# A change to a kernel

A Trainium2 kernel in raw Bass. Each change is traced through the code before it is run; then its result is given, and at the end why.

## The inputs

From the reference program:

~~~python
kernel_name = 'mk_vit_tower_postln_d1_tok_img768_r4_d5e3ba'
~~~

The reference program's inputs, by name, type and shape:

~~~text
x: float32 [64, 3, 96, 96]
L0_tok_W: float32 [192, 768]
L0_tok_b: float32 [192]
L0_attn_w_qkv: float32 [192, 576]
L0_attn_w_proj: float32 [192, 192]
L0_attn_b_proj: float32 [192]
L0_attn_temperature: float32 [12, 1, 1]
L0_ffn_input_ids: int32 [1, 512]
L0_ffn_gate_w: float32 [192, 8]
L0_ffn_gate_bias: float32 [8]
L0_ffn_w1: float32 [8, 192, 768]
L0_ffn_w2: float32 [8, 768, 192]
L0_ffn_w3: float32 [8, 192, 768]
L0_ffn_w1s: float32 [192, 768]
L0_ffn_w2s: float32 [768, 192]
L0_ffn_w3s: float32 [192, 768]
~~~

## The kernel

This version passes the check below. Parts that the changes do not touch are left out, as marked.

~~~python
from contextlib import ExitStack
import numpy as np
import concourse.bass as bass
from concourse import mybir
ALU = mybir.AluOpType
ACT = mybir.ActivationFunctionType
AX = mybir.AxisListType
F32 = mybir.dt.float32
F16 = mybir.dt.float16
I32 = mybir.dt.int32
IMAGES, CHAN, SIDE, PATCH = 64, 3, 96, 16
GRID = SIDE // PATCH
# ... lines 13 to 15 left out
C = 192
# ... lines 17 to 23 left out
G = 8
GT = G * N
GROUPS = IMAGES // G
TM = 96
GTILES = GT // TM
E, I = 8, 768
IC = I // 128
XT = 128
SHT = TOKENS // XT
# ... lines 33 to 41 left out
C2 = C - C1
UPW = 2 * I
DNW = IC * C
STW = 2 * UPW + DNW
TAIL, MAIN, DOWN = 0, UPW, 2 * UPW
MAIN_LO, DOWN_LO = STW, STW + UPW
WF = STW + UPW + DNW
# ... lines 49 to 52 left out
NSC = 5
# ... lines 54 to 62 left out
    return out, at
PAR, PAR_W = _columns([
    ("wtok", KI * C), ("wq", 2 * 2 * RT), ("wk", 2 * 2 * RT), ("wv", 2 * C), ("wproj", 2 * C),
    ("btok", 2), ("bproj", 2), ("wgate", 2 * E), ("temp", TRIPLES), ("gbias", E)])
CON, CON_W = _columns([
    ("ident", 128), ("before", XT), ("eye", N), ("qmask", HH), ("omask", HH), ("rank8", E),
    ("rowid", SHT), ("padid", 1), ("steps", SHT), ("tileno", RTILES), ("upto", E * E), ("below", E * E)])
def build_program(nc, xT, params, consts, w_all, out, xbuf, dbuf, ybuf, rbuf):
    ctx = ExitStack()
    def sb(name, shape, dt=F32):
        return ctx.enter_context(nc.sbuf_tensor(name, shape, dt))
    def sem(name):
        return ctx.enter_context(nc.semaphore(name))
# ... lines 76 to 81 stand in the diff
        wstat = sb("wstat", [128, 4])
        wscale = sb("wscale", [128, 1])
        rscale = sb("rscale", [128, E + 1])
        shc = sb("shc", [128, NSC])
        tile_w = sb("tile_w", [1, RTILES], I32)
        sct = sb("sct", [128, NSC, RTILES])
        ones = sb("ones", [128, 128])
        mhalf = sb("mhalf", [128, 3 * E])
        phalf = sb("phalf", [TM, GTILES * E])
        rl = sb("rl", [TM, 12, GTILES * E])
        rtop = sb("rtop", [TM, 2, GTILES])
        rout = sb("rout", [TM, GTILES, 3, E])
        ones16 = sb("ones16", [128, XT], F16)
        before16 = sb("before16", [128, XT], F16)
        both = sb("both", [128, SHT * E], F16)
# ... lines 97 to 129 left out
        S, PT = [A["S0"], A["S1"]], [A["PT0"], A["PT1"]]
# ... lines 131 to 142 left out
        hhT = over("kT", 2 * C, (2, IC, XT), F16)
        h1 = over("vv", 0, (SHT, HW))
        h1_id = over("vv", 0, (SHT * HW,)).bitcast(I32).rearrange("p (k n) -> p k n", n=HW)[:, :, ROW_ID]
        acc = over("vv", SHT * HW, (SHT, C))
        assert a_at["vv"] == B_FROM and 2 * C + IC * XT <= a_at["vv"] - a_at["kT"]
        assert 2 * WF == SHT * 2 * C * 2
        fin = view(W16[:, WF:3 * WF].bitcast(F32), (SHT, 2, C))
        SE = SHT * E
        def routing(at, *shape):
            return view(par[:, at:at + int(np.prod(shape))], shape)
        R3 = routing(0, SHT, 3, E)
        own_at = 3 * SE
        small_at = 9 * SE
# ... lines 156 to 162 stand in the diff
        def K(name):
            a, b = CON[name]
            return con[:, a:b]
        wtok = P("wtok").rearrange("p (c n) -> p c n", c=KI)
        wq = P("wq").rearrange("p (c t n) -> p c t n", c=2, t=2)
        wk = P("wk").rearrange("p (c t n) -> p c t n", c=2, t=2)
        wv = P("wv").rearrange("p (c n) -> p c n", c=2)
        wproj = P("wproj").rearrange("p (t n) -> p t n", t=2)
        wgate = P("wgate").rearrange("p (c n) -> p c n", c=2)
        ident = K("ident")
        s_par = sem("params_in")
        s_xin = sem("group_in")
        s_zero = sem("zeroed")
# ... lines 176 to 196 left out
        s_pj = sem("proj_done")
        s_var = sem("var_ready")
        s_rstd = sem("rstd_ready")
        s_h1 = sem("h1_ready")
        s_h1o = sem("h1_out")
        s_hTd = sem("h1T_done")
        s_h1T = sem("h1T_ready")
        s_lg = sem("logits_done")
        s_lgr = sem("logits_ready")
        s_ntemp = sem("temperature_mask")
        s_st = sem("stats_ready")
        s_ag = sem("mean_var_ready")
# ... lines 209 to 214 stand in the diff
        s_ws = sem("weights_scale")
        s_whi = sem("weights_hi")
        s_wlo = sem("weights_lo")
        s_ra = sem("softplus_act")
        s_rg = sem("choice_chain")
        s_rs = sem("sqrt_ready")
        s_rc = sem("choice_ready")
        s_rco = sem("choice_out")
        s_rlast = sem("last_choice_out")
        s_rin = sem("choices_in")
        s_route = sem("routing_chain")
        s_both = sem("both_choices")
# ... lines 227 to 244 left out
        s_yd = sem("y_done")
        s_y = sem("y_read")
        s_yo = [sem(f"y_out{i}") for i in range(2)]
        s_shc = sem("shared_scales")
# ... lines 249 to 262 left out
        def wait_apart(eng, signal, count):
            count = count if isinstance(count, int) else eng.compute_val(count)
            eng.wait_ge(s_par, 32)
            eng.wait_ge(signal, count)
# ... lines 267 to 281 left out
        ZPART = RTILES // (GROUPS - 2)
        BATCHES = [(0, 6), (6, 12), (12, 18)]
        LATE = SHT - 2
        NORMS = [(0, 6), (6, 12), (12, LATE), (LATE, SHT)]
        RUNS = [(0, 0, 9), (0, 9, SHT), (1, 0, 9), (1, 9, SHT)]
        FIN_AT = SH1 + RTILES + 5
        EMBED_AFTER = (2, 5, 8, 11, 13, 15)
        COUNT_AT = 3
        WEIGHTS_AT = COUNT_AT + 2
        STRAIGHT = SH1
        block = ctx.enter_context(nc.Block())
        @block.sync
# ... lines 294 to 305 stand in the diff
                             ).then_inc(s_zfill, 16)
            def store_group(g):
                sp.wait_ge(s_h1, g * GTILES + GTILES)
                sp.dma_start(xbuf[bass.ds(g * GT, GT), :].rearrange("(t p) n -> p t n", p=TM),
                             h1g).then_inc(s_h1o, 16)
            def store_choice(g):
                sp.wait_ge(s_rc, g + 1)
                sp.dma_start(rbuf[bass.ds(g * GT, GT), :].rearrange("(t p) n -> p t n", p=TM),
                             rout[:, :, :, :].rearrange("p t w e -> p t (w e)")).then_inc(s_rco, 16)
            sp.dma_start(par[:, :], params).then_inc(s_par, 16)
            load_group(0)
# ... lines 317 to 341 stand in the diff
            def load_x(row, b):
                for at, a, n in ((0, 0, C1), (C1, C1, C2), (C, C1, C2)):
                    sp.dma_start(xt[:, b, at:at + n], xbuf[bass.ds(row, XT), a:a + n]).then_inc(s_xl[b], 16)
            def load_slots(t, b):
                sp.dma_start(xt[:, b, 0:C], dbuf[bass.ds(t * XT, XT), 0:C]).then_inc(s_xl[b], 16)
                sp.dma_start(xt[:, b, C:2 * C1], dbuf[bass.ds(t * XT, XT), C1:C]).then_inc(s_xl[b], 16)
                sp.dma_start(slot[:, bass.ds(t, 1), :], dbuf[bass.ds(t * XT, XT), C:HW]
                             .rearrange("p (o n) -> p o n", o=1)).then_inc(s_xl[b], 16)
            sp.wait_ge(s_tok, 2 * GROUPS)
# ... lines 351 to 357 stand in the diff
                             ).then_inc(s_h1in[q], 16)
            sp.wait_ge(s_xd, 1)
            load_x(2 * XT, 0)
            store_group(GROUPS - 1)
# ... lines 362 to 369 stand in the diff
            load_h1(0)
            sp.wait_ge(s_xd, 3)
            load_x(4 * XT, 0)
            load_h1(1)
            sp.wait_ge(s_xd, 4)
            load_x(5 * XT, 1)
            load_h1(2)
            def next_x(skipped):
                def body(n, b):
                    sp.wait_ge(s_xd, n - 1)
                    load_x((n - skipped) * XT, b)
                return body
# ... lines 382 to 408 left out
        def _(pe):
            def embed(g, mt):
# ... lines 411 to 415 left out
                def chunk(c):
                    if c == 0:
                        wait()
                    m = pe.matmul(bank[mt][0:HC, 0:GT], wtok[:, c, mt * HC:(mt + 1) * HC], xin[:, c, :],
# ... lines 420 to 423 left out
            def project(g, x):
                if x == 0:
                    pe.wait_ge(s_hT, g * 2 + 2)
                elif not first(g):
                    pe.wait_ge(s_sm, g * 2)
                w, b0 = ((wq, 0), (wk, 6))[x]
                for tp in range(2):
                    for c in range(2):
                        m = pe.matmul(bank[b0 + tp][0:RT, 0:GT], w[0:HC, c, tp, :], hT[:, c, :, 0:N],
                                      start=(c == 0), stop=(c == 1))
                    m.then_inc(s_qk, 1)
            def values(g):
                pe.wait_ge(s_q, g * 2 + 2)
                for half in range(2):
                    for pair in range(2):
                        at = half * 4 + pair * 2
                        for c in range(2):
                            st = hT[:, c, at:at + 2, :].rearrange("p r m -> p (r m)")
                            m = pe.matmul(bank[half][:, pair * C:(pair + 1) * C], st, wv[0:HC, c, :],
                                          start=(c == 0), stop=(c == 1))
                    m.then_inc(s_vd, 1)
            def scores(g, h, between=None):
                if h == 0:
                    pe.wait_ge(s_q, g * 2 + 2)
                    pe.wait_ge(s_k, g * 2 + 2)
                n = 0
                for tp in range(2):
                    for b in range(4):
                        for j in range(2):
                            im, at = h * 4 + b, (tp * 4 + b) * N
                            m = pe.matmul(bank[4 + 2 * h + j][0:ROWS, at:at + N],
                                          qblk[64 * j:64 * j + 48, tp, im, :],
                                          kT[64 * j:64 * j + 48, tp, im * N:(im + 1) * N], start=True, stop=True)
                            n += 1
# ... lines 458 to 464 stand in the diff
                wait_apart(pe, s_pn, g * 2 + h + 1)
                for pair in range(2):
                    for j in range(2):
                        for tp in range(2):
                            at = ((j * 2 + tp) * 2 + pair) * 2
                            src = S[h][:, at:at + 2, :].rearrange("p r m -> p (r m)")
                            m = pe.transpose(bank[2 + pair][:, (tp * 2 + j) * ROWS:(tp * 2 + j + 1) * ROWS],
                                             src, ident[0:ROWS, 0:ROWS])
                    m.then_inc(s_T, 1)
            def heads(g, h):
                pe.wait_ge(s_v, g * 2 + 2)
                if h == 1:
# ... lines 477 to 480 left out
                for r in range(2):
                    for tp in range(2):
                        for pair in range(2):
                            for j in range(2):
# ... lines 485 to 487 left out
                                m = pe.matmul(bank[4 + r][64 * j:64 * j + wide, at:at + ROWS],
# ... lines 489 to 492 left out
            def proj(g):
                pe.wait_ge(s_oT, g * 4 + 4)
                pe.wait_ge(s_h0b, g + 1)
                for t in range(GTILES):
                    o = bank[6 + t // 2][0:TM, (t % 2) * C:(t % 2 + 1) * C]
# ... lines 498 to 504 left out
            def router_T(g, b0=2):
                pe.wait_ge(s_h1, g * GTILES + GTILES)
                for t in range(GTILES):
                    for c in range(2):
                        at = ((t % 2) * 2 + c) * TM
                        m = pe.transpose(bank[b0 + t // 2][0:HC, at:at + TM],
# ... lines 511 to 513 left out
            def router(g, b0=2):
                pe.wait_ge(s_h1T, g * 2 + 2)
                for t in range(GTILES):
                    for c in range(2):
                        m = pe.matmul(bank[b0 + 1][0:TM, 400 + t * E:400 + (t + 1) * E], h1T[:, t, c, :],
                                      wgate[0:HC, c, :], start=(c == 0), stop=(c == 1))
                m.then_inc(s_lg, 1)
            def weights_sum(e, o):
                pe.wait_ge(s_wm, e * 2 + 2)
                for part in range(2):
                    m = pe.matmul(o, ones[:, :], wsq[:, part:part + 1], start=(part == 0), stop=(part == 1),
                                  skip_group_check=True)
                m.then_inc(s_wM, 1)
            def counts(i):
                pe.wait_ge(s_both, 1)
                pe.wait_ge(s_xT, i + 2)
                o = bank[7][:, 2 * XT:2 * XT + SE + E]
# ... lines 531 to 539 left out
            def X(i, b):
# ... lines 541 to 543 left out
                if isinstance(i, int) and i == COUNT_AT + 2:
                    pe.wait_ge(s_cntr, 1)
                for c in range(2):
                    m = pe.transpose(bank[7][:, c * XT:(c + 1) * XT], xt[:, b, c * C1:(c + 1) * C1], ident)
                m.then_inc(s_xd, 1)
            def U(i, b, off):
                pe.wait_ge(s_xT, i + 1)
                for n in range(2):
                    for k in range(2):
                        if not first(i):
                            pe.wait_ge(s_sg if k == 0 else s_up, i * 2 + n - 1)
                        col = k * I + n * (I // 2)
                        parts = ((0, 0, MAIN), (0, 0, MAIN_LO), (1, 0, MAIN), (0, 1, TAIL), (1, 1, TAIL))
                        for z, (lo, tail, at) in enumerate(parts):
                            m = pe.matmul(bank[2 * k + n][:, 0:I // 2], xT16[:, b, lo, tail, :],
                                          W16[:, bass.ds(off + at + col, I // 2)],
                                          start=(z == 0), stop=(z == len(parts) - 1))
                        m.then_inc(s_ud, 1)
            def H(i):
                for q in range(2):
                    pe.wait_ge(s_h, i * 2 + q + 1)
                    for c in range(3):
# ... lines 566 to 577 stand in the diff
                                      start=(ic == 0 and z == 0), stop=(ic == IC - 1 and z == 2))
                m.then_inc(s_yd, 1)
            def shared(i):
# ... lines 581 to 587 stand in the diff
                    X(i + 1, 1 - b)
# ... lines 589 to 595 stand in the diff
                put = embed(0, mt)
                for c in range(KI):
# ... lines 598 to 603 stand in the diff
                if not start:
                    router_T(g - 1)
                scores(g, 1, None if last else embed(g + 1, 1))
                if not start:
                    router(g - 1)
                    pe.wait_ge(s_lgr, g)
                probsT(g, 0)
                if not last:
                    project(g + 1, 0)
                heads(g, 0)
                probsT(g, 1)
                if not last:
                    project(g + 1, 1)
                heads(g, 1)
                if not last:
                    values(g + 1)
                    pe.wait_ge(s_k, g * 2 + 4)
                else:
                    X(0, 0)
                    pe.wait_ge(s_xT, 1)
                proj(g)
            group(0, start=True)
            with pe.Fori(1, GROUPS - 1) as g:
                group(g)
            group(GROUPS - 1, last=True)
            U(0, 0, 0)
            router_T(GROUPS - 1, 4)
            X(1, 1)
# ... lines 632 to 638 stand in the diff
            step(SH1, 0, shared, expert_of)
            tiles_from(pe, SH1 + 1, SH2, lambda i, b: step(i, b, expert_of, expert_of))
            step(SH2, SH2 % 2, expert_of, shared)
            tiles_from(pe, SH2 + 1, ALLT - 1, lambda i, b: step(i, b, shared, shared))
            step(ALLT - 1, (ALLT - 1) % 2, shared, shared, more=False)
            H(ALLT - 1)
            D(ALLT - 1, 0)
        @block.scalar
        def _(act):
            AC = nc.scalar
            def hT_out(g):
                if not first(g):
                    act.wait_ge(s_h0b, g)
                for mt in range(2):
                    act.wait_ge(s_tok, g * 2 + mt + 1)
                    AC.activation(hT[:, mt, :, 0:N], bank[mt][0:HC, 0:GT].rearrange("p (b n) -> p b n", b=G),
                                  ACT.Identity, bias=P("btok")[0:HC, mt:mt + 1]).then_inc(s_hT, 1)
            def k_out(g):
                for tp in range(2):
                    act.wait_ge(s_qk, g * 4 + 3 + tp)
                    AC.copy(kT[:, tp, :], bank[6 + tp][0:RT, 0:GT]).then_inc(s_k, 1)
            def v_out(g):
                for half in range(2):
                    act.wait_ge(s_vd, g * 2 + half + 1)
                    AC.copy(vv[:, half * 2:half * 2 + 2, :],
                            bank[half][:, 0:2 * C].rearrange("p (a n) -> p a n", a=2)).then_inc(s_v, 1)
            def exps(g, h):
                act.wait_ge(s_sub, g * 2 + h + 1)
                AC.activation(S[h][:, :, 0:N], S[h][:, :, 0:N], ACT.Exp).then_inc(s_ex, 1)
            def probsT_out(g, h):
                for pair in range(2):
                    act.wait_ge(s_T, g * 4 + h * 2 + pair + 1)
                    AC.copy(PT[h][:, pair, :], bank[2 + pair][:, 0:TRIPLES * ROWS]).then_inc(s_PT, 1)
            def h1T_out(g, b0=2):
                act.wait_ge(s_hTd, g * 2 + 1)
                AC.copy(h1T[:, 0:2, :, :], bank[b0][0:HC, 0:4 * TM]
                        .rearrange("p (t c n) -> p t c n", t=2, c=2)).then_inc(s_h1T, 1)
                act.wait_ge(s_hTd, g * 2 + 2)
                AC.copy(h1T[:, 2, :, :], bank[b0 + 1][0:HC, 0:2 * TM]
                        .rearrange("p (c n) -> p c n", c=2)).then_inc(s_h1T, 1)
            def logits_out(g, b0=2):
                act.wait_ge(s_lg, g + 1)
                if not first(g):
                    act.wait_ge(s_rc, g)
                src = bank[b0 + 1][0:TM, 400:400 + GTILES * E]
                AC.activation(rl[:, 1, :], src, ACT.Abs).then_inc(s_ra, 1)
                AC.copy(rl[:, 0, :], src).then_inc(s_lgr, 1)
                act.wait_ge(s_ra, g * 3 + 1)
                AC.activation(rl[:, 2, :], rl[:, 1, :], ACT.Exp, scale=-1.0).then_inc(s_ra, 1)
# ... lines 688 to 709 stand in the diff
                    logits_out(g - 1)
                exps(g, 1)
# ... lines 712 to 723 stand in the diff
                return sct[:, c, bass.ds(i - SH1, 1)]
            def x_hi(i, b):
                act.wait_ge(s_xd, i + 1)
                AC.activation(xT16[:, b, 0, :, :], bank[7][:, 0:2 * XT].rearrange("p (c n) -> p c n", c=2),
                              ACT.Copy, scale=XS).then_inc(s_xh, 1)
            def silu(i, col):
                for n in range(2):
                    if not first(i):
                        act.wait_ge(s_h, i * 2 + n - 1)
                    wait_apart(act, s_ud, i * 4 + 2 * n + 1)
                    AC.activation(sg[:, n * (I // 2):(n + 1) * (I // 2)], bank[n][:, 0:I // 2], ACT.Silu,
                                  scale=col).then_inc(s_sg, 1)
            def h_hi(i, col):
                for q in range(2):
                    wait_apart(act, s_hd, i * 2 + q + 1)
                    AC.activation(hhT[:, 0, q * 3:q * 3 + 3, :], bank[4 + q][:, 0:3 * XT]
                                  .rearrange("p (c n) -> p c n", c=3), ACT.Copy, scale=col).then_inc(s_hhi, 1)
            def y_out(i, b, reused=True):
# ... lines 742 to 744 left out
                wait_apart(act, s_yd, i + 1)
                AC.activation(yy[:, b, :], bank[6][:, 0:C], ACT.Copy,
                              scale=slot_ys[:, bass.ds(i - SH1, 1)]).then_inc(s_y, 1)
            def final_norm(q):
                lo, hi = NORMS[q]
                act.wait_ge(s_fnm, q + 1)
                for k in range(lo, hi):
                    m = AC.activation(acc[:, k, :], acc[:, k, :], ACT.Identity, scale=frs[:, k:k + 1],
                                      bias=fnm[:, k:k + 1])
                m.then_inc(s_fn, 1)
            def step(i, b, prev, cur, more=True):
                h_hi(i - 1, scale(i - 1, H_S) if prev else shc[:, H_S:H_S + 1])
                if more:
                    x_hi(i + 1, 1 - b)
# ... lines 759 to 768 stand in the diff
                group(g)
            group(GROUPS - 1, last=True)
            x_hi(0, 0)
            act.wait_ge(s_shc, 1)
            silu(0, shc[:, SILU_S:SILU_S + 1])
            h1T_out(GROUPS - 1, 4)
            x_hi(1, 1)
            logits_out(GROUPS - 1, 4)
            h_hi(0, shc[:, H_S:H_S + 1])
            softplus_ln(GROUPS - 1)
# ... lines 779 to 788 stand in the diff
            for i in (SH1 + 1, SH1 + 2):
                step(i, i % 2, True, True)
                y_out(i - 1, (i - 1) % 2, reused=False)
            def routed(i, b):
                step(i, b, True, True)
                y_out(i - 1, 1 - b)
            tiles_from(act, SH1 + 3, SH2, routed)
            step(SH2, SH2 % 2, True, False)
            y_out(SH2 - 1, (SH2 - 1) % 2)
            tiles_from(act, SH2 + 1, ALLT - 1, lambda i, b: step(i, b, False, False))
            step(ALLT - 1, (ALLT - 1) % 2, False, False, more=False)
            h_hi(ALLT - 1, shc[:, H_S:H_S + 1])
# ... lines 801 to 803 left out
        def _(dve):
            V = nc.vector
            def q_out(g):
                for tp in range(2):
                    dve.wait_ge(s_qk, g * 4 + 1 + tp)
                    src = bank[tp][0:RT, 0:GT].rearrange("p (b o n) -> p b o n", b=G, o=1).to_broadcast([RT, G, HH, N])
# ... lines 810 to 812 left out
            def mask_max(g, h):
                dve.wait_ge(s_S, g * 2 + h + 1)
                s = S[h][:, :, 0:N]
                for j in range(2):
                    m = V.tensor_tensor(S[h][:, j * 8:j * 8 + 8, 0:N].rearrange("p (t b) m -> p t b m", t=2),
                                        bank[4 + 2 * h + j][0:ROWS, 0:8 * N].rearrange("p (t b m) -> p t b m", t=2, b=4),
# ... lines 819 to 831 left out
            def heads_out(g, h, between=lambda: None):
                for r in range(2):
                    dve.wait_ge(s_O, g * 4 + h * 2 + r + 1)
                for k in range(HH):
                    for r in range(2):
                        src = bank[4 + r][0:RT, 0:4 * ROWS].rearrange("p (t a x) -> p t a x", t=2, a=2)[:, :, :, k * N:(k + 1) * N]
# ... lines 838 to 847 left out
            def norm(g, between):
                for t in range(GTILES):
                    dve.wait_ge(s_pj, g * GTILES + min(2 * (t // 2) + 2, GTILES))
                    V.bn_stats(stats[:, t, :], bank[6 + t // 2][0:TM, (t % 2) * C:(t % 2 + 1) * C]).then_inc(s_st, 1)
# ... lines 852 to 863 left out
                for t in range(GTILES):
                    V.tensor_scalar(h1g[:, t, :], bank[6 + t // 2][0:TM, (t % 2) * C:(t % 2 + 1) * C],
                                    mv[:, t, 0:1], rstd[:, t:t + 1], ALU.subtract, ALU.mult).then_inc(s_h1, 1)
            def choice(g):
# ... lines 868 to 870 left out
                def step(ins):
                    n[0] += 1
                    ins.then_inc(s_rg, 1)
# ... lines 874 to 930 left out
                        m.then_inc(s_rc, 1)
                assert n[0] == ROUTE_G
            def weights_scale(e, total):
                dve.wait_ge(s_wM, e + 1)
                V.tensor_scalar(wstat[:, 0:1], total, 2.0 ** -120, None, ALU.max).then_inc(s_wst, 1)
                dve.wait_ge(s_wst, e * 4 + 1)
                V.tensor_scalar(wstat[:, 1:2].bitcast(I32), wstat[:, 0:1].bitcast(I32), 1, 0x3F800000,
                                ALU.logical_shift_right, ALU.bitwise_and).then_inc(s_wst, 1)
                dve.wait_ge(s_wst, e * 4 + 2)
                V.tensor_scalar(wstat[:, 2:3], wstat[:, 1:2], 2.0 ** 64, None, ALU.mult).then_inc(s_wst, 1)
                dve.wait_ge(s_wst, e * 4 + 3)
                V.tensor_copy(rscale[:, bass.ds(e, 1)], wstat[:, 2:3])
# ... lines 943 to 957 stand in the diff
                V.tensor_scalar(cols(CLIP_HI), q, LIMIT * XS * WS, None, ALU.mult)
                V.tensor_scalar(cols(CLIP_LO), q, -LIMIT * XS * WS, None, ALU.mult)
                V.tensor_scalar(cols(H_S), r, HS / (XS * WS), None, ALU.mult)
                V.tensor_scalar(cols(Y_S), r, 1.0 / (HS * WS), None, ALU.mult).then_inc(done, 1)
            def group(g, start=False, last=False):
                steps = iter(()) if start else choice(g - 1)
                def between(count=1):
# ... lines 965 to 982 stand in the diff
                    x_lo(0, 0)
                norm(g, between)
                between(ROUTE_G)
            def scale(i, c):
                return sct[:, c, bass.ds(i - SH1, 1)]
            def x_lo(i, b):
                dve.wait_ge(s_xh, i + 1)
                V.scalar_tensor_tensor(out=xT16[:, b, 1, :, :], in0=bank[7][:, 0:2 * XT].rearrange("p (c n) -> p c n", c=2),
                                       scalar=XS, in1=xT16[:, b, 0, :, :], op0=ALU.mult, op1=ALU.subtract).then_inc(s_xT, 1)
            def h_lo(i, col):
                for q in range(2):
                    dve.wait_ge(s_hhi, i * 2 + q + 1)
                    V.scalar_tensor_tensor(out=hhT[:, 1, q * 3:q * 3 + 3, :], in0=bank[4 + q][:, 0:3 * XT]
# ... lines 996 to 998 left out
            def up_h(i, hi, lo):
                for n in range(2):
                    part = slice(n * (I // 2), (n + 1) * (I // 2))
                    dve.wait_ge(s_ud, i * 4 + 2 * n + 2)
                    V.tensor_scalar(up[:, part], bank[2 + n][:, 0:I // 2], hi, lo, ALU.min, ALU.max).then_inc(s_up, 1)
# ... lines 1004 to 1009 left out
            def y_add(i, t):
                dve.wait_ge(s_yd, i + 1)
                V.scalar_tensor_tensor(out=acc[:, bass.ds(t, 1), :].rearrange("p o n -> p (o n)"), in0=bank[6][:, 0:C],
                                       scalar=shc[:, Y_S:Y_S + 1],
                                       in1=h1[:, bass.ds(t, 1), 0:C].rearrange("p o n -> p (o n)"),
                                       op0=ALU.mult, op1=ALU.add).then_inc(s_y, 1)
            def step(i, b, prev, cur, more=True, aside=None):
                h_lo(i - 1, scale(i - 1, H_S) if prev else shc[:, H_S:H_S + 1])
                if more:
                    x_lo(i + 1, 1 - b)
                if aside:
                    aside()
                if cur:
                    up_h(i, scale(i, CLIP_HI), scale(i, CLIP_LO))
                else:
                    up_h(i, shc[:, CLIP_HI:CLIP_HI + 1], shc[:, CLIP_LO:CLIP_LO + 1])
            dve.wait_ge(s_par, 32)
            V.tensor_copy(before16[:, :], K("before"))
            V.tensor_scalar(ntemp, P("temp")[0:ROWS], -1.0, None, ALU.mult).then_inc(s_ntemp, 1)
            dve.wait_ge(s_ntemp, 1)
            for tp in range(2):
                for j in range(2):
                    t = 2 * tp + j
                    V.tensor_scalar(tmask[:, j, tp, :], K("eye")[0:ROWS], ntemp[:, t:t + 1], 1.0,
                                    ALU.mult, ALU.add).then_inc(s_ntemp, 1)
# ... lines 1035 to 1042 stand in the diff
            n = [0]
            def link(ins, wait=True):
                n[0] += 1
                ins.then_inc(s_route, 1)
                if wait:
                    dve.wait_ge(s_route, n[0])
            flat = lambda i: routing(3 * SE + i * SE, SE)
            cube = lambda i: routing(3 * SE + i * SE, SHT, E)
            over_k = lambda v: v.rearrange("p (o e) -> p o e", o=1).to_broadcast([XT, SHT, E])
            chosen = [R3[:, :, c, :] for c in range(2)]
            score = R3[:, :, 2, :]
            ends, nt, base = (routing(small_at + i * E, E) for i in range(3))
            posf = [routing(small_at + 3 * E + i * SHT, SHT) for i in range(2)]
# ... lines 1056 to 1059 left out
            def positions():
                dve.wait_ge(s_cnt, 1)
                rows = routing(3 * SE, SHT + 1, E)
                V.tensor_copy(rows.rearrange("p k e -> p (k e)"), bank[7][:, 2 * XT:2 * XT + SE + E]).then_inc(s_cntr, 1)
                dve.wait_ge(s_cntr, 1)
                count = rows[:, SHT, :]
                ge, sq = cube(2).rearrange("p k e -> p (k e)").rearrange("p (e s) -> p e s", e=E), routing(3 * SE + 3 * SE, E, E)
                link(V.tensor_tensor(ge, count.rearrange("p (e o) -> p e o", o=1).to_broadcast([XT, E, SHT]),
# ... lines 1068 to 1080 left out
            def tile_tables():
# ... lines 1082 to 1092 left out
                link(V.tensor_scalar(r[0:1], idx[0:1], float(WF), float(WF), ALU.mult, ALU.add))
# ... lines 1094 to 1100 left out
                scale_columns(lambda c: sct[:, c, :], r, q, s_pos)
# ... lines 1102 to 1113 left out
            CLIPS = shc[:, CLIP_HI:CLIP_HI + 1], shc[:, CLIP_LO:CLIP_LO + 1]
            up_h(0, *CLIPS)
            x_lo(1, 1)
            steps = choice(GROUPS - 1)
            def choose(count):
                for _ in range(count):
                    next(steps, None)
            step(1, 1, False, False, aside=lambda: choose(ROUTE_GS))
            dve.wait_ge(s_h1in[0], 16)
            y_add(0, 0)
            step(2, 0, False, False, aside=lambda: choose(ROUTE_G))
            y_add(1, 1)
            for i in range(3, STRAIGHT):
                if i == 6:
                    for q in (1, 2):
                        dve.wait_ge(s_h1in[q], 16)
                step(i, i % 2, False, False)
                if i == COUNT_AT:
# ... lines 1132 to 1146 stand in the diff
                y_add(i - 1, i - 1)
            tiles_from(dve, STRAIGHT, SH1, shared)
            dve.wait_ge(s_pos, 2)
            step(SH1, 0, False, True)
            y_add(SH1 - 1, SH1 - 1)
            tiles_from(dve, SH1 + 1, SH2, lambda i, b: step(i, b, True, True))
            def finish(q):
                lo, hi = NORMS[q]
                rows = acc[:, lo:hi, :]
                if hi < SHT:
                    dve.wait_ge(s_y01, q + 1)
                    V.tensor_tensor(rows, rows, fin[:, lo:hi, 0, :], ALU.add).then_inc(s_fa, 1)
                    dve.wait_ge(s_fa, q + 1)
# ... lines 1160 to 1180 left out
            for i in range(SH2, ALLT):
                step(i, i % 2, i == SH2, False, more=(i < ALLT - 1))
                if i > SH2:
                    if i - 1 - RTILES == LATE:
                        dve.wait_ge(s_hy, 1)
                    y_add(i - 1, i - 1 - RTILES)
                if i == ALLT - 1:
                    finish(0)
            h_lo(ALLT - 1, shc[:, H_S:H_S + 1])
            finish(1)
            mean_rstd(0)
            y_add(ALLT - 1, SHT - 1)
# ... lines 1193 to 1198 left out
        def _(pool):
# ... lines 1200 to 1230 left out
            def group(g, start=False, last=False):
                normalise(g, 0)
                normalise(g, 1)
                if not start:
                    scores_sqrt(g - 1)
                pool.wait_ge(s_var, g + 1)
                PO.tensor_tensor(rstd, veps, mhalf[0:TM, 0:GTILES], ALU.pow).then_inc(s_rstd, 1)
                if not last:
                    h0b_out(g + 1)
            h0b_out(0)
            group(0, start=True)
            group(1)
            with pool.Fori(2, GROUPS - 1) as g:
                group(g)
            group(GROUPS - 1, last=True)
            scores_sqrt(GROUPS - 1)
            pool.wait_ge(s_rc, GROUPS)
            PO.dma_start(rbuf[(GROUPS - 1) * GT:TOKENS, :].rearrange("(t p) n -> p t n", p=TM),
                         rout[:, :, :, :].rearrange("p t w e -> p t (w e)")).then_inc(s_rlast, 16)
            pool.wait_ge(s_rlast, 16)
            pool.wait_ge(s_rco, 16 * (GROUPS - 1))
            pool.wait_ge(s_pj, GROUPS * GTILES)
# ... lines 1253 to 1256 left out
            pool.wait_ge(s_zfill, 16 * (GROUPS - 1))
            pool.wait_ge(s_wgt, 1)
            pool.wait_ge(s_pos, 1)
            def dispatch(r):
                c, lo, hi = RUNS[r]
                for k in range(lo, hi):
                    PO.indirect_dma_start(dbuf[:, :], bass.IndirectOffsetOnAxis(ap=pos[:, c, k:k + 1], axis=0),
# ... lines 1264 to 1276 left out
            def store_slots(t):
# ... lines 1278 to 1280 left out
                PO.indirect_dma_start(ybuf[:, :], bass.IndirectOffsetOnAxis(ap=slot[:, t, 0:1].bitcast(I32), axis=0),
# ... lines 1282 to 1322 left out
def kernel(x, L0_tok_W, L0_tok_b, L0_attn_w_qkv, L0_attn_w_proj, L0_attn_b_proj, L0_attn_temperature,
# ... lines 1324 to 1365 left out
    tail = np.concatenate([w_up[:, C1:], w_up[:, C1:]], 1)
    down = w2.reshape(E + 1, IC, 128, C).transpose(0, 2, 1, 3).reshape(E + 1, 128, DNW)
    arrays = {
        "xT": patches.reshape(KI, 128, TOKENS), "params": params, "consts": consts,
        "w_all": np.concatenate([tail, w_up[:, :C1], down], 2)}
# ... lines 1371 to 1382 left out
~~~

## The check

Each version is built for the chip and then run in the instruction-level simulator with its race detector on. The run must end, and the outputs must be finite and agree with the reference within bounds. A version can fail by a data race, a semaphore race, a deadlock, NaN or inf, wrong values, a read of memory that it has not written, or a refusal by the build. The simulator fills memory that was never written with NaN and refuses most reads of bytes that still belong to an earlier tile.

## Change 1, to the kernel above

~~~diff
--- before.py
+++ after.py
@@ -76,6 +76,7 @@
     with ctx:
         W16 = sb("W16", [128, (E + 1) * WF], F16)
         stage = sb("stage", [128, STW])
+        stage_1 = W16[:, (E - 1) * WF:(E + 1) * WF].bitcast(F32)[:, 0:STW]
         par = sb("par", [128, PAR_W])
         con = sb("con", [128, CON_W])
         wsq = sb("wsq", [128, 2])
@@ -156,7 +157,6 @@
         assert small_at + 3 * RTILES + 2 * SHT + 5 * E <= PAR["btok"][0] and RTILES * E <= 3 * SE
         bank = [ctx.enter_context(nc.psum_tensor(f"bank{i}", [128, 512], F32)) for i in range(8)]
         wtotal = bank[5][:, 500:501]
-        wtotal_last = bank[6][:, 256:257]
         def P(name):
             a, b = PAR[name]
             return par[:, a:b]
@@ -209,6 +209,7 @@
         s_su = sem("sums_ready")
         s_ext = sem("heads_partly_read")
         s_win = [sem(f"weights_in_{x}") for x in ("main", "tail")]
+        s_win_1 = [sem(f"second_weights_in_{x}") for x in ("main", "tail")]
         s_wm = sem("weights_row_squares")
         s_wM = sem("weights_squares")
         s_wst = sem("weights_scale_steps")
@@ -294,12 +295,12 @@
         def _(sp):
             def load_group(g):
                 sp.dma_start(xin, xT[:, :, bass.ds(g * GT, GT)].rearrange("c p n -> p c n")).then_inc(s_xin, 16)
-            def load_main(e):
-                sp.dma_start(stage[:, MAIN:STW], w_all[bass.ds(e, 1), :, MAIN:STW]
-                             .rearrange("o p n -> p (o n)")).then_inc(s_win[0], 16)
-            def load_tail(e):
-                sp.dma_start(stage[:, TAIL:MAIN], w_all[bass.ds(e, 1), :, TAIL:MAIN]
-                             .rearrange("o p n -> p (o n)")).then_inc(s_win[1], 16)
+            def load_main(e, staged=stage, landed=s_win[0]):
+                sp.dma_start(staged[:, MAIN:STW], w_all[bass.ds(e, 1), :, MAIN:STW]
+                             .rearrange("o p n -> p (o n)")).then_inc(landed, 16)
+            def load_tail(e, staged=stage, landed=s_win[1]):
+                sp.dma_start(staged[:, TAIL:MAIN], w_all[bass.ds(e, 1), :, TAIL:MAIN]
+                             .rearrange("o p n -> p (o n)")).then_inc(landed, 16)
             def zero_rows(tile, tiles):
                 sp.dma_start(dbuf[bass.ds(tile * XT, tiles * XT), :].rearrange("(t p) n -> p t n", p=128),
                              zero.rearrange("p (o n) -> p o n", o=1).to_broadcast([128, tiles, HW])
@@ -317,25 +318,31 @@
             sp.dma_start(con[:, :], consts).then_inc(s_par, 16)
             load_main(0)
             load_tail(0)
+            load_main(1, stage_1, s_win_1[0])
+            load_tail(1, stage_1, s_win_1[1])
             sp.wait_ge(s_tok, 2)
             load_group(1)
+            sp.wait_ge(s_wlo, 1)
+            load_main(2)
+            sp.wait_ge(s_wlo, 2)
+            load_tail(2)
             sp.wait_ge(s_pad, 1)
             zero_rows(ZPART * (GROUPS - 2), RTILES - ZPART * (GROUPS - 2))
-            def group(g, load=True, choice=True, store=True, tail=True):
+            def group(g, load=True, choice=True, store=True, weights=True):
                 if load:
                     sp.wait_ge(s_tok, g * 2 + 4)
                     load_group(g + 2)
-                wait_apart(sp, s_wlo, g * 2 + 1)
-                load_main(g + 1)
-                if tail:
-                    wait_apart(sp, s_wlo, g * 2 + 2)
-                    load_tail(g + 1)
+                if weights:
+                    wait_apart(sp, s_wlo, g * 2 + 3)
+                    load_main(g + 2)
+                    wait_apart(sp, s_wlo, g * 2 + 4)
+                    load_tail(g + 2)
                 if choice:
                     zero_rows((g - 1) * ZPART, ZPART)
                     store_choice(g - 1)
                 if store:
                     store_group(g)
-            group(0, choice=False)
+            group(0, choice=False, weights=False)
             with sp.Fori(1, GROUPS - 2) as g:
                 group(g)
             group(GROUPS - 2, load=False)
@@ -351,7 +358,6 @@
             sp.wait_ge(s_h1o, 16 * (GROUPS - 1))
             load_x(0, 0)
             load_x(XT, 1)
-            group(GROUPS - 1, load=False, store=False, choice=False, tail=False)
             def load_h1(q):
                 lo, hi = BATCHES[q]
                 sp.dma_start(h1[:, lo:hi, 0:C], xbuf[lo * XT:hi * XT, :].rearrange("(k p) n -> p k n", p=XT)
@@ -362,8 +368,6 @@
             store_choice(GROUPS - 2)
             sp.wait_ge(s_xd, 2)
             load_x(3 * XT, 1)
-            sp.wait_ge(s_wlo, 2 * GROUPS)
-            load_tail(GROUPS)
             sp.wait_ge(s_h1o, 16 * GROUPS)
             sp.wait_ge(s_lgr, GROUPS)
             sp.wait_ge(s_pj, GROUPS * GTILES)
@@ -458,7 +462,7 @@
                             if n == 16:
                                 m.then_inc(s_S, 1)
                             if h == 0 and n == 14:
-                                weights_sum(g, wtotal)
+                                weights_sum(g + 1, wtotal)
                             if between and n in EMBED_AFTER:
                                 between(EMBED_AFTER.index(n))
             def probsT(g, h):
@@ -566,12 +570,10 @@
                         ic = q * 3 + c
                         m = pe.transpose(bank[4 + q][:, c * XT:(c + 1) * XT], hh[:, ic * 128:(ic + 1) * 128], ident)
                     m.then_inc(s_hd, 1)
-            def D(i, off, summing=False):
+            def D(i, off):
                 pe.wait_ge(s_hlo, i * 2 + 2)
                 if not first(i):
                     pe.wait_ge(s_y, i)
-                if summing:
-                    weights_sum(E, wtotal_last)
                 for ic in range(IC):
                     for z, (lo, at) in enumerate(((0, DOWN), (0, DOWN_LO), (1, DOWN))):
                         m = pe.matmul(bank[6][:, 0:C], hhT[:, lo, ic, :], W16[:, bass.ds(off + at + ic * C, C)],
@@ -581,7 +583,7 @@
                 return 0
             def expert_of(i):
                 return pe.value_load(tile_w[0:1, bass.ds(i - SH1, 1)], min_val=0, max_val=E * WF)
-            def step(i, b, prev, cur, more=True, counting=False, summing=False):
+            def step(i, b, prev, cur, more=True, counting=False):
                 prev, cur = prev(i - 1), cur(i)
                 H(i - 1)
                 if more:
@@ -589,7 +591,7 @@
                 U(i, b, cur)
                 if counting:
                     counts(i)
-                D(i - 1, prev, summing)
+                D(i - 1, prev)
             pe.wait_ge(s_par, 32)
             pe.wait_ge(s_zero, 1)
             for mt in range(2):
@@ -598,6 +600,7 @@
                     put(c)
             project(0, 0)
             project(0, 1)
+            weights_sum(0, wtotal)
             values(0)
             def group(g, start=False, last=False):
                 scores(g, 0, None if last else embed(g + 1, 0))
@@ -632,7 +635,7 @@
             router(GROUPS - 1, 4)
             pe.wait_ge(s_lgr, GROUPS)
             for i in range(1, COUNT_AT + 2):
-                step(i, i % 2, shared, shared, counting=(i == COUNT_AT), summing=(i == COUNT_AT + 1))
+                step(i, i % 2, shared, shared, counting=(i == COUNT_AT))
             tiles_from(pe, COUNT_AT + 2, SH1, lambda i, b: step(i, b, shared, shared))
             pe.wait_ge(s_pos, 2)
             pe.wait_ge(s_wlo, 2 * (E + 1))
@@ -688,22 +691,23 @@
             def softplus_ln(g):
                 act.wait_ge(s_ra, g * 3 + 2)
                 AC.activation(rl[:, 3, :], rl[:, 2, :], ACT.Ln, bias=ones[0:TM, 0:1]).then_inc(s_ra, 1)
-            def weights_hi(e, parts=(0, 1)):
+            def weights_hi(e, parts=(0, 1), staged=stage):
                 wait_apart(act, s_ws, e + 1)
                 for part in parts:
                     a, b = ((MAIN, STW), (TAIL, MAIN))[part]
-                    AC.activation(W16[:, bass.ds(e * WF + a, b - a)], stage[:, a:b], ACT.Copy,
+                    AC.activation(W16[:, bass.ds(e * WF + a, b - a)], staged[:, a:b], ACT.Copy,
                                   scale=wscale[:, 0:1]).then_inc(s_whi, 1)
-            def weights_squares(e):
+            def weights_squares(e, count, staged=stage, landed=s_win):
                 for i, (a, b) in enumerate(((MAIN, STW), (TAIL, MAIN))):
-                    wait_apart(act, s_win[i], e * 16 + 16)
-                    AC.activation(W16[:, bass.ds(e * WF + a, b - a)], stage[:, a:b], ACT.Square,
+                    wait_apart(act, landed[i], count)
+                    AC.activation(W16[:, bass.ds(e * WF + a, b - a)], staged[:, a:b], ACT.Square,
                                   accum_out=wsq[:, i:i + 1]).then_inc(s_wm, 1)
             def group(g, start=False, last=False):
+                staged = stage_1 if start else stage
                 exps(g, 0)
                 if not start:
                     h1T_out(g - 1)
-                weights_hi(g, (0,))
+                weights_hi(g + 1, (0,), staged)
                 if not last:
                     hT_out(g + 1)
                 if not start:
@@ -712,12 +716,12 @@
                 probsT_out(g, 0)
                 if not start:
                     softplus_ln(g - 1)
-                weights_hi(g, (1,))
+                weights_hi(g + 1, (1,), staged)
                 probsT_out(g, 1)
                 if not last:
                     k_out(g + 1)
                     v_out(g + 1)
-                    weights_squares(g + 1)
+                    weights_squares(g + 2, g * 16 + 32)
             def scale(i, c):
                 if isinstance(i, int) and (i < SH1 or i >= SH2):
                     return shc[:, c:c + 1]
@@ -759,10 +763,12 @@
                 silu(i, scale(i, SILU_S) if cur else shc[:, SILU_S:SILU_S + 1])
             act.wait_ge(s_par, 32)
             act.wait_ge(s_zero, 1)
+            weights_squares(0, 16)
             hT_out(0)
             k_out(0)
+            weights_hi(0)
             v_out(0)
-            weights_squares(0)
+            weights_squares(1, 16, stage_1, s_win_1)
             group(0, start=True)
             group(1)
             with act.Fori(2, GROUPS - 1) as g:
@@ -779,10 +785,7 @@
             x_hi(2, 0)
             silu(1, shc[:, SILU_S:SILU_S + 1])
             for i in range(2, WEIGHTS_AT):
-                if i == COUNT_AT:
-                    weights_squares(E)
                 step(i, i % 2, False, False)
-            weights_hi(E)
             tiles_from(act, WEIGHTS_AT, SH1, lambda i, b: step(i, b, False, False))
             act.wait_ge(s_pos, 2)
             step(SH1, 0, False, True)
@@ -943,15 +946,15 @@
                 V.reciprocal(wstat[:, 3:4], wstat[:, 2:3]).then_inc(s_wst, 1)
                 dve.wait_ge(s_wst, e * 4 + 4)
                 V.tensor_scalar(wscale[:, 0:1], wstat[:, 3:4], WS, None, ALU.mult).then_inc(s_ws, 1)
-            def weights_lo_main(e):
+            def weights_lo_main(e, staged=stage):
                 dve.wait_ge(s_whi, e * 2 + 1)
-                V.scalar_tensor_tensor(out=W16[:, bass.ds(e * WF + STW, UPW + DNW)], in0=stage[:, MAIN:STW],
+                V.scalar_tensor_tensor(out=W16[:, bass.ds(e * WF + STW, UPW + DNW)], in0=staged[:, MAIN:STW],
                                        scalar=wscale[:, 0:1], in1=W16[:, bass.ds(e * WF + MAIN, UPW + DNW)],
                                        op0=ALU.mult, op1=ALU.subtract).then_inc(s_wlo, 1)
-            def weights_lo_tail(e):
+            def weights_lo_tail(e, staged=stage):
                 dve.wait_ge(s_whi, e * 2 + 2)
                 tail = W16[C2:128, bass.ds(e * WF + TAIL, UPW)]
-                V.scalar_tensor_tensor(out=tail, in0=stage[C2:128, TAIL:MAIN], scalar=wscale[C2:128, 0:1], in1=tail,
+                V.scalar_tensor_tensor(out=tail, in0=staged[C2:128, TAIL:MAIN], scalar=wscale[C2:128, 0:1], in1=tail,
                                        op0=ALU.mult, op1=ALU.subtract).then_inc(s_wlo, 1)
             def scale_columns(cols, r, q, done):
                 V.tensor_scalar(cols(SILU_S), r, 1.0 / (XS * WS), None, ALU.mult)
@@ -965,18 +968,18 @@
                     for _ in range(count):
                         next(steps, None)
                 mask_max(g, 0)
-                weights_scale(g, wtotal)
+                weights_scale(g + 1, wtotal)
                 sums(g, 0)
                 mask_max(g, 1)
                 sums(g, 1)
-                weights_lo_main(g)
+                weights_lo_main(g + 1, stage_1 if start else stage)
                 between(2)
                 heads_out(g, 0)
                 between()
                 if not last:
                     q_out(g + 1)
                 between(2)
-                weights_lo_tail(g)
+                weights_lo_tail(g + 1, stage_1 if start else stage)
                 between(4)
                 heads_out(g, 1)
                 if last:
@@ -1035,8 +1038,11 @@
             dve.wait_ge(s_ntemp, 5)
             dve.wait_ge(s_zero, 1)
             q_out(0)
+            weights_scale(0, wtotal)
+            scale_columns(lambda c: shc[:, c:c + 1], wstat[:, 2:3], wstat[:, 3:4], s_shc)
+            weights_lo_main(0)
+            weights_lo_tail(0)
             group(0, start=True)
-            scale_columns(lambda c: shc[:, c:c + 1], wstat[:, 2:3], wstat[:, 3:4], s_shc)
             with dve.Fori(1, GROUPS - 1) as g:
                 group(g)
             group(GROUPS - 1, last=True)
@@ -1132,15 +1138,8 @@
                     both_choices()
                     weights_of_choices()
                     positions()
+                y_add(i - 1, i - 1)
                 if i == COUNT_AT + 1:
-                    dve.wait_ge(s_yd, i)
-                    weights_scale(E, wtotal_last)
-                y_add(i - 1, i - 1)
-                if i == COUNT_AT + 2:
-                    weights_lo_main(E)
-                elif i == COUNT_AT + 3:
-                    weights_lo_tail(E)
-                elif i == COUNT_AT + 4:
                     tile_tables()
             def shared(i, b):
                 step(i, b, False, False)
~~~

### Trace

1. The hunks, in diff order.
 - `stage_1`: fp32 view of W16's last two expert slots, 4224 words.
 - `wtotal_last` (bank 6) is removed.
 - `s_win_1`: two new semaphores.
 - `load_main`/`load_tail` take a destination and a semaphore.
 - SP prologue: loads experts 0 and 1, then expert 2 behind `s_wlo` 1 and 2. `group` loads `g + 2` behind `g*2+3` and `g*2+4`; group 0 loads no weights, and the late loads go.
 - PE: `weights_sum(g + 1, wtotal)` inside scores, `weights_sum(0, wtotal)` between `project(0, 1)` and `values(0)`, and no summing in D.
 - ACT: squares(0), hi(0) and squares(1) in the prologue, then hi(g+1) and squares(g+2) per group; the late ones go.
 - DVE: scale, columns and both lo halves of expert 0 before group 0; expert g+1 in group g; late work removed, `tile_tables` at COUNT_AT+1.

2. Sizes. UPW = 1536 and DNW = 1152, so STW = 4224 and WF = 6912. `stage_1` starts at fp16 column 7·6912 = 48384 and takes 8448 columns, up to 56832. That is inside 9·6912 = 62208. The offset is 96768 bytes, a multiple of 4. It covers slot 7 and the first 1536 columns of slot 8. No new SBUF allocation is made.

3. Does anything overwrite `stage_1` before its last reader? The readers are squares(1), hi(1) and lo(1), all finished by `s_wlo` = 4. Slot 6 ends at 48384 exactly. Slot 7 is first written by squares(7) in ACT group 5, behind `s_win[0]` = 112. SP issues that load after waiting `s_wlo` ≥ 13, so lo_tail(1) is long complete. Other early views of W16 might stand in left-out lines; `fin` covers slots 1 and 2 and is late.

4. Load counts. `s_win[0]` gets 16 from expert 0, then 16 from each of experts 2 to 8: 128 in all. squares(2) waits 32 at g=0, squares(3) 48 at g=1, squares(8) 6·16+32 = 128 at g=6. Each count needs every DMA so far, and each next load waits until its stage half was consumed. Expert 1 uses `s_win_1` alone, count 16. These match.

5. Stage reuse. load_main(2) waits `s_wlo` ≥ 1, which is lo_main(0). That follows `s_whi` ≥ 1, and ACT's squares(0) precedes hi(0). load_tail(2) waits 2. In group 1, `g*2+3` = 5 is lo_main(2), before load_main(3). In group 6, 15 is lo_main(7), before load_main(8). Correct.

6. Counters on the chain. hi(0) brings `s_whi` to 2; hi(1) part 0 gives 3 and lo_main(1) waits 3. `s_wst` runs 0 to 4 for expert 0, and weights_scale(1) waits 5 to 8. PE finally waits `s_wlo` ≥ 18, which lo_tail(8) in group 7 reaches.

7. Can the prologue lock up? PE's weights_sum(0) needs `s_wm` ≥ 2, from ACT's first work, which needs only DMAs. ACT's hi(0) needs `s_ws` ≥ 1 from DVE, which needs `s_wM` ≥ 1 from PE. ACT's v_out(0) sits behind hi(0), and values(0) needs only `s_q`. PE's weights_sum(1) at n == 14 needs `s_wm` ≥ 4, from squares(1) after v_out(0), which values(0) feeds. No cycle. SP stops at `s_wlo` 2 after load_group(1) is issued, and nothing upstream needs SP.

8. `wsq` and `wscale` reuse. squares(1) overwrites `wsq` after hi(0) waited `s_ws` ≥ 1, so PE has read it. weights_scale(1) rewrites `wscale` after `s_wM` ≥ 2, which follows squares(1), which follows hi(0) on ACT's FIFO. DVE's own lo_tail(0) is earlier on its queue, and weights_scale(1) waits for later DVE increments of `s_wst` (5 to 8) before it rewrites `wscale`.

9. `wstat` for `scale_columns`: `wstat[:, 2:3]` and `3:4` carry increments, and weights_scale waits `e*4+4` before `wscale`. Both values are visible. weights_scale(1) rewrites them only after further waits. `s_shc` still gets its increment before ACT's silu(0).

10. PSUM, bank 5. `wtotal` is column 500; scores(g, 0) writes columns 0 to 287 of banks 4 and 5 (`bank[4 + 2 * h + j]`). Bytes are disjoint, but the Trainium skill's PSUM page states that two engines on one bank and quadrant collide even at disjoint columns, and that guarding goes by bank. In a steady group, DVE reads `wtotal` after mask_max waited `s_S`, raised at n == 16, so PE has finished with bank 5. PE's next bank 5 use is heads, whose inputs pass through DVE's later sums.

11. The new prologue read: is DVE's `V.tensor_scalar(wstat[:, 0:1], total, ...)` for expert 0 ordered before PE's scores(0, 0)? PE order is weights_sum(0), values(0), scores(0, 0). values waits `s_q` ≥ 2; scores waits `s_q` ≥ 2 and `s_k` ≥ 2. `s_q` comes from q_out(0), which is before weights_scale(0) on DVE. `s_k` comes from ACT's k_out(0), which is before hi(0), the only ACT wait on `s_ws`. So neither wait covers the read.

12. Does anything else cover it before the first bank 5 write? With tp=0, b=0, j=1 the second matmul (n=2) writes bank 5. The embed callback first runs after n=2. The first PE wait that includes the read is weights_sum(1) at n == 14, through `s_wm` ≥ 4, squares(1), hi(0) and `s_ws` ≥ 1. By then bank 5 has been written at n = 2, 4, ..., 14. Rows 0 to 107 touch all four quadrants, and `wtotal` is read on all 128 partitions. The pair is unordered.

13. How near in time? DVE reaches the read right after q_out(0), while PE runs eight values matmuls, so actual overlap is improbable; a detector that goes by order would still flag it. The kernel elsewhere guards by bank: X at `COUNT_AT + 2` waits `s_cntr` though its columns 0 to 255 are disjoint from the counts at 256 upward, norm waits for both tiles of a bank, and the removed `dve.wait_ge(s_yd, i)` before reading `wtotal_last` did the same in bank 6.

14. The late part. D loses its sum, so bank 6 has only its own group. `tile_tables` moves earlier on DVE; `rscale[E]` was written in group 7. positions runs at COUNT_AT, before it on the same queue. The scratch lines are left out, so an overlap with Pool's reads cannot be judged. Values should match, since the same arithmetic runs per expert.

15. Weighing. Counts, stage reuse, deadlock and values close. What remains is the unordered pair on bank 5: DVE's read of `wtotal` for expert 0 against PE's scores(0, 0). It is present on every schedule as a missing order, though a time-based check could miss it. The forecast is a PSUM bank race.

Verdict before the run: it fails with a data race (chance of passing: 38 in 100).

### Result

The version failed with a data race.

~~~text
PsumBankConflict: PSUM bank conflict (core 0): PE WRITE(bank5) and the earlier DVE READ(bank5) both use PSUM bank 5, partitions 0-31, and nothing orders them: the earlier instruction is DVE instruction #9 and engine PE is only synchronized with DVE instructions through #8.
Prior Instruction I-3673 : DVE TensorScalarPtr wait:S[weights_squares]>=1 out=[dt.float32@wstat_set:[[4, 128], [1, 1]]] in=[dt.float32@bank5_set+500:[[512, 128], [1, 1]], 0.000000000000000000000000000000000000752316384526264] op0=AluOpType.max reverse0=False op1=AluOpType.bypass reverse1=False apply_transpose=False is_tensor_scalar_addr=False is_scalar_tensor_tensor=False is_tensor_tensor_scan=False negate_second_output=False  update:S[weights_scale_steps]++1
Current Instruction I-404 :  PE Matmult out=[dt.float32@bank5_set:[[512, 108], [1, 36]]] in=[dt.float32@arena_set+809600:[[12580, 48], [1, 36]], dt.float32@arena_set+807872:[[12580, 48], [1, 108]]] start_tensor_calc=True stop_tensor_calc=True tile_size=(64, 128) tile_position=(64, 0) 
~~~

## Trying a fix

Steps 11 and 12 found this fault. DVE #9 is weights_scale(0, wtotal)'s first read, bank5+500; the PE Matmult is scores(0, 0), whose order reaches only DVE #8. PE needs a wait on that read's own s_wst increment before its next bank 5 write.

~~~diff
--- before.py
+++ after.py
@@ -603,4 +603,5 @@
             weights_sum(0, wtotal)
             values(0)
+            pe.wait_ge(s_wst, 1)
             def group(g, start=False, last=False):
                 scores(g, 0, None if last else embed(g + 1, 0))
~~~

The read raises s_wst to 1, so the wait orders it before every scores(0, 0) write. Its supplier, weights_sum(0), is already issued, and squares(0) needs only loads, so no cycle forms; later s_wst increments follow the first. Steady groups read wtotal after s_S and before sums. The remaining risk is a hidden second fault: left-out early views of W16 under stage_1, or the earlier tile_tables sharing scratch with other readers. Chance of passing: 80 in 100.

The patched version passed the check.

The run confirms that the message's pair is now ordered and that no second fault shows in the simulator; the patched version was not run on a chip. The wait cures the fault and keeps the whole change. It gives up only the overlap of `scores(0, 0)` with the read; a wait for `s_ws` 1 there would also order the pair, but later. The forecast's "squares(0) needs only loads" is false: `act.wait_ge(s_zero, 1)` precedes it too.

## Why change 1 failed

The rule is in the message and on the Trainium skill's PSUM page: two engines on one bank and quadrant collide even at disjoint columns. In the earlier kernel the sum stood at n == 14, and DVE read it after `mask_max(g, 0)` had waited for n == 16; PE's next bank 5 write, in `heads`, lay behind DVE's later `sums`. A chip would be harmed if the two overlap; that they do is not run.

The trace in hindsight. The forecast was right. Steps 11 and 12 decided it: neither `s_q` nor `s_k` covers the read, and n=2 is the first bank 5 write after `weights_sum(0, wtotal)`.
Step 7, "which needs only DMAs", is false: `act.wait_ge(s_zero, 1)` also precedes `weights_squares(0, 16)`.
Step 11, "the only ACT wait on `s_ws`", is false: `weights_hi(1)` in group 0 also waits, for 2; the first such wait is still `weights_hi(0)`.
Step 12's "The first PE wait that includes the read is weights_sum(1) at n == 14" is not supported: the wait of `embed(1, 0)`, called after n=2, is in left-out lines, and that embed reuses bank 0, which `v_out(0)` reads behind `weights_hi(0)`. The write at n=2 comes before either wait, so the forecast stands.
The result settles the doubt of steps 13 and 15 whether a time-based check could miss the pair: the message goes by order. The patched version's pass settles for the simulator step 14's doubt, which rested on left-out lines, and step 3's left-out views. Step 13's "improbable" overlap was a guess, not run.

To carry over. When a PSUM scratch result is produced earlier than before, find the next access by another engine, read or write, anywhere in that bank and quadrants, and check that a wait on that engine before this access includes the scratch read, even where the columns are disjoint.
